# A change to a kernel

A Trainium2 kernel in Tile for eight cores. Each change is traced through the code before it is run; then its result is given, and at the end why.

## The inputs

From the reference program:

~~~python
kernel_name = 'mk_adj_resnorm_d1_adj_256_233329'
_drawn_inputs = setup_float32
def setup_float32(seed: int = 0):
    np.random.seed(seed)
    _w = jnp.asarray
    def _rec_inputs():
        import jax
        import jax.numpy as jnp
        _gk = jax.random.key(0)
        x = -0.0005207 + 1.001 * jax.random.normal(jax.random.fold_in(_gk, 1), (8, 2048, 256), jnp.float32)
        _a = jax.random.bernoulli(jax.random.fold_in(_gk, 2), 0.0078125, (8, 2048, 2048))
        _a = jnp.logical_or(_a, jnp.swapaxes(_a, -1, -2))
        _a = jnp.logical_or(_a, jnp.eye(2048, dtype=bool))
        _af = _a.astype(jnp.float32)
        _af = _af * jax.random.uniform(jax.random.fold_in(_gk, 3), (8, 2048, 2048), jnp.float32, 0.05, 1)
        adj = _af
        return x, adj
    x, adj = _rec_inputs()
    def _L0_gnn_setup():
        import math
        import jax, jax.numpy as jnp
        import numpy as np
        HIDDEN = 256
        HEADS = 8
        HEAD_DIM = HIDDEN // HEADS
        key = jax.random.key(0)
        ks = jax.random.split(key, 8)
        b, n = (2, 4096)
        node_state = jax.random.normal(ks[0], (b, n, HIDDEN), dtype=jnp.float32)
        adjacency = jax.random.uniform(ks[1], (b, n, n), dtype=jnp.float32)
        s = 1.0 / math.sqrt(HIDDEN)
        Wq = jax.random.uniform(ks[2], (HIDDEN, HIDDEN), jnp.float32, -s, s)
        Wk = jax.random.uniform(ks[3], (HIDDEN, HIDDEN), jnp.float32, -s, s)
        Wv = jax.random.uniform(ks[4], (HIDDEN, HIDDEN), jnp.float32, -s, s)
        Wo = jax.random.uniform(ks[5], (HIDDEN, HIDDEN), jnp.float32, -s, s)
        bo = jax.random.uniform(ks[6], (HIDDEN,), jnp.float32, -s, s)
        return {'node_state': node_state, 'adjacency': adjacency, 'Wq': Wq, 'Wk': Wk, 'Wv': Wv, 'Wo': Wo, 'bo': bo}
    _L0_gnn_all = _L0_gnn_setup()
    _L0_gnn_in = {k: v for k, v in _L0_gnn_all.items() if k in ('Wq', 'Wk', 'Wv', 'Wo', 'bo', )}
    del _L0_gnn_all
    return {
        "x": x,
        "adj": adj,
        "L0_gnn_Wq": _L0_gnn_in["Wq"],
        "L0_gnn_Wk": _L0_gnn_in["Wk"],
        "L0_gnn_Wv": _L0_gnn_in["Wv"],
        "L0_gnn_Wo": _L0_gnn_in["Wo"],
        "L0_gnn_bo": _L0_gnn_in["bo"],
    }
def setup_float32(seed=0):
    import zlib
    import numpy as np
    out = dict(_drawn_inputs(seed))
    spreads = {}
    factors = {}
    for name, (base, spread) in spreads.items():
        noise = np.random.default_rng([zlib.crc32(name.encode()), seed]).standard_normal(out[name].shape)
        drawn = base * np.exp(spread * noise) if base else spread * noise
        out[name] = jnp.asarray(drawn.astype(out[name].dtype))
    for name, factor in factors.items():
        out[name] = (out[name] * factor).astype(out[name].dtype)
    return out
def setup_inputs():
    return {k: jnp.asarray(v).astype(jnp.bfloat16) for k, v in setup_float32(0).items()}
~~~

## The kernel

This version passes the check below.

~~~python
from contextlib import ExitStack
import concourse.tile as tile
from concourse import bass, mybir
from concourse.masks import make_identity
F32 = mybir.dt.float32
BF16 = mybir.dt.bfloat16
ACTF = mybir.ActivationFunctionType
ALU = mybir.AluOpType
ENG = mybir.EngineType
N = 2048
D = 256
QB = 512
NCH = N // QB
NKB = 16
REC_LO, REC_HI = 2.0 ** -90, 2.0 ** 40
ADJ_HI = 2.0 ** 60
SCALE = 32.0 ** -0.5
GROUPS = [(0, 3), (3, 3), (6, 2)]
LAG = 4
LAG0 = 6
V_ACT = ()
EARLY = 16
SKIPS = ()
NG = 18
BLOCKS = [(0, 0, 4), (1, 0, 4), (2, 0, 4), (3, 0, 2), (3, 2, 1), (3, 3, 1)]
LAST = len(BLOCKS) - 1
def input_shard_spec():
    b = ("core_a", "core_b", "hbm")
    return {"x": (b, None, None), "adj": (b, None, None)}
def kernel(tc: tile.TileContext, ins: dict, outs: list) -> None:
    nc = tc.nc
    x, adj = ins["x"], ins["adj"]
    out = outs[0]
    with ExitStack() as es:
        const = es.enter_context(tc.sbuf_pool(name="const", bufs=1))
        ms = es.enter_context(ExitStack())
        adjp = ms.enter_context(tc.sbuf_pool(name="adjp", bufs=2))
        pp = ms.enter_context(tc.sbuf_pool(name="pp", bufs=10))
        small = ms.enter_context(tc.sbuf_pool(name="small", bufs=2))
        pools = {}
        ident = const.tile([128, 128], BF16, name="ident")
        make_identity(nc, ident[:])
        V1 = const.tile([128, NKB, 8, 33], BF16, name="V1")
        nc.gpsimd.memset(V1[:, :, :, 32:33], 1.0)
        onesrow = const.tile([128, QB], BF16, name="onesrow")
        nc.vector.memset(onesrow[:], 1.0)
        bomat = const.tile([128, D], BF16, name="bomat")
        nc.gpsimd.memset(bomat[:], 0.0)
        eps = const.tile([128, 1], F32, name="eps")
        nc.gpsimd.memset(eps[:], 1e-5)
        eps6 = const.tile([128, 1], F32, name="eps6")
        nc.gpsimd.memset(eps6[:], 1e-6)
        RECS = const.tile([128, 16, 8, 1], F32, name="RECS")
        amax = const.tile([128, NCH, 8], F32, name="amax")
        good = const.tile([128, NG], BF16, name="good")
        flag = const.tile([1, 2], mybir.dt.int32, name="flag")
        xn = const.tile([128, NCH, 4, D], BF16, name="xn")
        wn = {}
        adjn = {}
        def load_x(c, eng=None):
            (eng or nc.sync).dma_start(out=xn[:, c, :, :], in_=x[0, c * QB:(c + 1) * QB, :].rearrange("(p t) c -> p t c", t=4))
        def load_w(nm):
            wn[nm] = const.tile([128, 2, D], BF16, name="wn" + nm)
            nc.sync.dma_start(out=wn[nm][:], in_=ins["L0_gnn_" + nm].rearrange("(a p) c -> p a c", p=128))
        def load_adj(qc, cs=range(4)):
            src = adj[0, qc * QB:(qc + 1) * QB, :].rearrange("(p t) k -> p t k", t=4)
            for c in cs:
                adjn[qc, c] = adjp.tile([128, 4, QB], BF16, name="adjn%d" % c, tag="adjn%d" % c)
                nc.sync.dma_start(out=adjn[qc, c][:], in_=src[:, :, c * QB:(c + 1) * QB])
        load_x(0, nc.scalar)
        load_w("Wq")
        load_w("Wk")
        load_x(1)
        load_w("Wv")
        load_adj(0, [0])
        load_x(2)
        load_adj(0, [1])
        load_x(3)
        load_adj(0, [2, 3])
        load_w("Wo")
        nc.sync.dma_start(out=bomat[0:1, :], in_=ins["L0_gnn_bo"][None, :])
        load_adj(1)
        wT = {}
        xT = const.tile([128, 2, N], BF16, name="xT")
        QT = [const.tile([128, N], BF16, name="QT%d" % g) for g in range(2)]
        KT = [const.tile([128, N], BF16, name="KT%d" % g) for g in range(2)]
        QZ = const.tile([128, 2, N], BF16, name="QZ")
        nc.gpsimd.memset(QZ[:], 0.0)
        adjT = {}
        step = [0, False]
        def copy(eng, dst, src):
            if eng == "act":
                nc.scalar.copy(dst, src)
            else:
                nc.vector.tensor_copy(out=dst, in_=src)
        def mtile(shape, dt):
            if step[1]:
                return pools["acc"].tile(shape, dt, name="acc", tag="acc")
            return pools["misc"].tile(shape, dt, name="m", tag="m")
        def weight_T(nm, eng="dve", ps=None):
            wT[nm] = const.tile([128, 2, D], BF16, name="wT" + nm)
            ps = mtile([128, 2 * QB], BF16) if ps is None else ps
            for a in range(2):
                for c in range(2):
                    nc.tensor.transpose(ps[:, c * D + a * 128: c * D + (a + 1) * 128], wn[nm][:, a, c * 128:(c + 1) * 128], ident[:])
            copy(eng, wT[nm][:].rearrange("p c d -> p (c d)"), ps[:, 0:QB])
        def x_T(c, eng="dve", ps=None):
            ps = mtile([128, 2 * QB], BF16) if ps is None else ps
            for a in range(2):
                for t in range(4):
                    nc.tensor.transpose(ps[:, a * QB + t * 128:a * QB + (t + 1) * 128], xn[:, c, t, a * 128:(a + 1) * 128], ident[:])
            copy(eng, xT[:, :, c * QB:(c + 1) * QB], ps[:].rearrange("p (a q) -> p a q", a=2))
        def proj_T(dst, nm, g, c, eng="dve", ps=None):
            ps = mtile([128, QB], F32) if ps is None else ps
            for a in range(2):
                nc.tensor.matmul(ps[:], wT[nm][:, a, g * 128:(g + 1) * 128], xT[:, a, c * QB:(c + 1) * QB],
                                 start=a == 0, stop=a == 1)
            copy(eng, dst[g][:, c * QB:(c + 1) * QB], ps[:])
            if dst is QT and g == 1:
                for j in range(2):
                    o = 64 + 32 * j
                    nc.sync.dma_start(out=QZ[o:o + 32, j, c * QB:(c + 1) * QB], in_=QT[1][o:o + 32, c * QB:(c + 1) * QB])
        def proj_V(g, c, eng="dve"):
            h0, nh = GROUPS[g]
            M = 32 * nh
            ps = mtile([128, 4, M], F32)
            for t in range(4):
                for a in range(2):
                    nc.tensor.matmul(ps[:, t, :], xT[:, a, c * QB + t * 128: c * QB + (t + 1) * 128],
                                     wT["Wv"][:, a, h0 * 32:h0 * 32 + M], start=a == 0, stop=a == 1)
            a = (V1[:, c * 4:c * 4 + 4, h0:h0 + nh, 0:32], ps[:].rearrange("p t (h d) -> p t h d", h=nh))
            if eng == "act":
                later.setdefault((step[0] + 1, "act"), []).append((0, copy, (eng,) + a))
            else:
                copy(eng, *a)
        def adj_T(qc, kp):
            if kp == 0:
                adjT[qc] = adjp.tile([128, NKB, QB], BF16, name="adjT")
            ps = mtile([128, 2, QB], BF16)
            for i in range(2):
                kb = kp * 2 + i
                c, t = kb // 4, kb % 4
                for qt in range(4):
                    nc.tensor.transpose(ps[:, i, qt * 128:(qt + 1) * 128],
                                        adjn[qc, c][:, qt, t:QB:4], ident[:])
            nc.vector.tensor_scalar(out=adjT[qc][:, kp * 2:kp * 2 + 2, :], in0=ps[:], scalar1=1e-6, scalar2=None,
                                    op0=ALU.add, op1=ALU.max, accum_out=amax[:, qc, kp:kp + 1])
        def warm(n):
            ps = mtile([128, QB], F32)
            for _ in range(n):
                nc.tensor.matmul(ps[:], onesrow[:, 0:128], onesrow[:], start=True, stop=True)
        slots = []
        first = {}
        for b, (c, t0, nt) in enumerate(BLOCKS):
            R = 4 // nt
            for g in range(3):
                first[b, g] = len(slots)
                slots += [(b, g, kb) for kb in range(0, NKB, R)]
        NS = len(slots)
        stile, ptile = {}, {}
        accs = {}
        attn_sb = {}
        def scores(i):
            b, g, kb = slots[i]
            c, t0, nt = BLOCKS[b]
            R, W = 4 // nt, nt * 128
            h0, nh = GROUPS[g]
            q0 = c * QB + t0 * 128
            s = pools["s"].tile([128, nh, R, W], F32, name="s", tag="s")
            for r in range(R):
                if g == 2:
                    for j in range(nh):
                        nc.tensor.matmul(s[:, j, r, :], KT[1][:, (kb + r) * 128:(kb + r + 1) * 128],
                                         QZ[:, j, q0:q0 + W], start=True, stop=True)
                    continue
                for j in range(nh):
                    f, o = (h0 + j) // 4, 32 * ((h0 + j) % 4)
                    nc.tensor.matmul(s[:, j, r, :], KT[f][o:o + 32, (kb + r) * 128:(kb + r + 1) * 128],
                                     QT[f][o:o + 32, q0:q0 + W], start=True, stop=True, tile_position=(o, 0))
            stile[i] = s
        def exp(i):
            b, g, kb = slots[i]
            nt = BLOCKS[b][2]
            nh = GROUPS[g][1]
            st = stile.pop(i)
            if i == NS - 1:
                ptile[i] = [pp.tile([128, nh, 2, nt * 128], BF16, name="p", tag="p") for _ in range(2)]
                for n, p in enumerate(ptile[i]):
                    nc.scalar.activation(p[:], st[:, :, 2 * n:2 * n + 2, :], ACTF.Exp, scale=SCALE)
                return
            p = pp.tile([128, nh, 4 // nt, nt * 128], BF16, name="p", tag="p")
            nc.scalar.activation(p[:].rearrange("p h r w -> p (h r w)"), st[:].rearrange("p h r w -> p (h r w)"),
                                 ACTF.Exp, scale=SCALE)
            ptile[i] = [p]
        def mult(i):
            b, g, kb = slots[i]
            c, t0, nt = BLOCKS[b]
            R, W = 4 // nt, nt * 128
            nh = GROUPS[g][1]
            R //= len(ptile[i])
            for n, p in enumerate(ptile[i]):
                k0 = kb + n * R
                a = adjT[c][:, k0:k0 + R, t0 * 128:t0 * 128 + W].unsqueeze(1).to_broadcast([128, nh, R, W])
                nc.vector.tensor_tensor(out=p[:], in0=p[:], in1=a, op=ALU.mult)
        def pv(i):
            b, g, kb = slots[i]
            nt = BLOCKS[b][2]
            R = 4 // nt
            h0, nh = GROUPS[g]
            hs, nhs, a = group_heads(b, g)
            if kb == 0 and h0 == hs:
                accs[b, a] = pools["misc" if b == LAST and g == 2 else "acc"].tile(
                    [128, nt, nhs, 33], F32, name="acc", tag="m" if b == LAST and g == 2 else "acc")
            acc = accs[b, a]
            ps = ptile.pop(i)
            for r in range(R):
                p, rp = ps[r * len(ps) // R], r % (R // len(ps))
                for j in range(nh):
                    for qt in range(nt):
                        nc.tensor.matmul(acc[:, qt, h0 - hs + j, :], p[:, j, rp, qt * 128:(qt + 1) * 128], V1[:, kb + r, h0 + j, :],
                                         start=(kb + r == 0 and h0 == hs and j == 0 and qt == 0), stop=kb + r == NKB - 1,
                                         skip_group_check=True)
        def group_heads(b, g):
            if b == LAST:
                return GROUPS[2] + (2,) if g == 2 else (0, 6, 0)
            return (0, 8, 0) if BLOCKS[b][2] == 1 else GROUPS[g] + (g,)
        def group_rec(b, g):
            c, t0, nt = BLOCKS[b]
            h0, nh, a = group_heads(b, g)
            nc.vector.reciprocal(RECS[:, c * 4 + t0:c * 4 + t0 + nt, h0:h0 + nh, :], accs[b, a][:, :, :, 32:33])
        def group_out(b, g):
            c, t0, nt = BLOCKS[b]
            h0, nh, a = group_heads(b, g)
            acc = accs.pop((b, a))
            if h0 == 0:
                attn_sb[b] = small.tile([128, nt, 8, 32], BF16, name="attn", tag="attn")
            rec = RECS[:, c * 4 + t0:c * 4 + t0 + nt, h0:h0 + nh, :]
            nc.vector.tensor_tensor(out=attn_sb[b][:, :, h0:h0 + nh, :], in0=acc[:, :, :, 0:32],
                                    in1=rec.to_broadcast([128, nt, nh, 32]), op=ALU.mult)
        def check_adj():
            ok = small.tile([128, NCH * 8], F32, name="oka", tag="oka")
            nc.vector.tensor_scalar(out=ok[:], in0=amax[:].rearrange("p c k -> p (c k)"), scalar1=ADJ_HI, scalar2=None, op0=ALU.is_le)
            nc.vector.tensor_reduce(out=good[:, 17:18], in_=ok[:], axis=mybir.AxisListType.X, op=ALU.min)
        def check_recs(t0, t1):
            n = (t1 - t0) * 8
            r = RECS[:, t0:t1, :, :].rearrange("p t h o -> p (t h o)")
            ok = small.tile([128, n], F32, name="ok", tag="ok")
            nc.vector.tensor_scalar(out=ok[:], in0=r, scalar1=REC_HI, scalar2=None, op0=ALU.is_le)
            both = good[:, 0:16] if n == 16 else ok[:]
            nc.vector.scalar_tensor_tensor(out=both, in0=r, scalar=REC_LO, in1=ok[:], op0=ALU.is_ge, op1=ALU.mult)
            if n > 16:
                nc.vector.tensor_reduce(out=good[:, 16:17], in_=ok[:], axis=mybir.AxisListType.X, op=ALU.min)
        attnT, ysb, mvs, rstds = {}, {}, {}, {}
        def attn_T(b):
            nt = BLOCKS[b][2]
            ps = mtile([128, 2, nt * 128], BF16)
            for t in range(nt):
                for a in range(2):
                    nc.tensor.transpose(ps[:, a, t * 128:(t + 1) * 128],
                                        attn_sb[b][:, t, a * 4:(a + 1) * 4, :].rearrange("p h d -> p (h d)"), ident[:])
            attnT[b] = small.tile([128, 2, nt * 128], BF16, name="attnT", tag="attnT")
            nc.vector.tensor_copy(out=attnT[b][:], in_=ps[:])
        def y_part(b, ts):
            c, t0, nt = BLOCKS[b]
            if b not in mvs:
                mvs[b] = small.tile([128, nt, 2], F32, name="mv", tag="mv")
                ysb[b] = small.tile([128, nt, D], F32, name="ysb", tag="ysb")
            ps = mtile([128, len(ts), D], F32)
            for n, t in enumerate(ts):
                nc.tensor.matmul(ps[:, n, :], ident[:], xn[:, c, t0 + t, :], start=True, stop=False)
                nc.tensor.matmul(ps[:, n, :], onesrow[:, 0:128], bomat[:], start=False, stop=False)
                for g in range(2):
                    nc.tensor.matmul(ps[:, n, :], attnT[b][:, g, t * 128:(t + 1) * 128], wT["Wo"][:, g, :],
                                     start=False, stop=g == 1)
            nc.vector.tensor_copy(out=ysb[b][:, ts[0]:ts[-1] + 1, :], in_=ps[:])
        sts = {}
        def ln_stats(b, t):
            sts[b, t] = small.tile([128, 6], F32, name="st", tag="st")
            nc.vector.bn_stats(out=sts[b, t][:], in_=ysb[b][:, t, :])
        def ln_aggr(b, t):
            nc.vector.bn_aggr(out=mvs[b][:, t, :], in_=sts.pop((b, t))[:])
        def ln_rstd(b):
            nt = BLOCKS[b][2]
            lnv = small.tile([128, nt], F32, name="lnv", tag="lnv")
            rstds[b] = small.tile([128, nt], F32, name="rstd", tag="rstd")
            nc.scalar.activation(lnv[:], mvs[b][:, :, 1], ACTF.Ln, bias=eps[:])
            nc.scalar.activation(rstds[b][:], lnv[:], ACTF.Exp, scale=-0.5)
        ress = {}
        def ln_apply(b, t):
            c, t0, nt = BLOCKS[b]
            if b not in ress:
                ress[b] = small.tile([128, nt * D + NG * (b == len(BLOCKS) - 1)], BF16, name="res", tag="res")
            res = ress[b]
            if b < len(BLOCKS) - 1:
                nc.vector.tensor_scalar(out=res[:, t * D:(t + 1) * D], in0=ysb[b][:, t, :], scalar1=mvs[b][:, t, 0:1],
                                        scalar2=rstds[b][:, t:t + 1], op0=ALU.subtract, op1=ALU.mult)
            else:
                yc = pp.tile([128, D], F32, name="yc", tag="p")
                nc.vector.tensor_scalar(out=yc[:], in0=ysb[b][:, t, :], scalar1=mvs[b][:, t, 0:1], scalar2=None, op0=ALU.subtract)
                nc.vector.tensor_scalar(out=res[:, 0:D], in0=yc[:], scalar1=rstds[b][:, t:t + 1], scalar2=None, op0=ALU.mult)
            if t < nt - 1:
                return
            last = b == len(BLOCKS) - 1
            W = nt * D + NG * last
            ev = adjp.tile([128, 8, W], BF16, name="every", tag="every")
            parts = [slice(0, 64), slice(64, 128)] if last else [slice(0, 128)]
            with tc.collective(replica_groups=[list(range(8))], shared_outs=[ev[:]], sems=len(parts)) as cc:
                for ps, recv in zip(parts, cc.sems):
                    cc.remote_dma_broadcast_einops(ev[ps], res[ps], remote_sem=recv, repeat="R p f -> S p R f")
                for ps, recv in zip(parts, cc.sems):
                    cc.wait_inc(recv, 16, acquire=[ev[ps]])
            for h, ps in enumerate(parts):
                dst = out[:, c * QB:(c + 1) * QB, :].rearrange("r (p t) c -> p r t c", t=4)[ps]
                eng = nc.scalar if h else nc.sync
                if nt == 1:
                    eng.dma_start(out=dst[:, :, t0, :], in_=ev[ps, :, 0:D])
                else:
                    for r in range(8):
                        eng.dma_start(out=dst[:, r, t0:t0 + nt, :], in_=ev[:, r, :].rearrange("p (t c) -> p t c", t=nt))
            if last:
                nc.vector.tensor_reduce(out=flag[0:1, 0:1], in_=ev[0:1, :, D:D + NG], axis=mybir.AxisListType.XY, op=ALU.min)
        tasks = []
        later = {}
        def task(due, ready, cost, fn, *a):
            tasks.append([due, ready, len(tasks), cost, fn, a])
        for c in range(1, 4):
            if c > 1:
                task(4 * c - 4, 0, 650, x_T, c)
                task(4 * c - 3, 0, 650, proj_T, KT, "Wk", 0, c)
        def vtask(due, cost, g, c, on_act):
            task(due, 0, 0 if on_act else cost, proj_V, g, c, "act" if on_act else "dve")
        for c in range(4):
            vtask(4 * c + LAG0 - 1, 600, 0, c, c in V_ACT)
        for kp in range(1, 8):
            task(2 * kp, 0, 650, adj_T, 0, kp)
        f = first[0, 1]
        task(f - 4, 0, 650, proj_T, QT, "Wq", 1, 0)
        for c in range(4):
            task(f + 4 * c - 4, 0, 650, proj_T, KT, "Wk", 1, c)
            vtask(f + 4 * c + LAG - 2, 600, 1, c, False)
            vtask(first[0, 2] + 4 * c + LAG - 2, 450, 2, c, False)
        task(first[1, 0], 20, 480, weight_T, "Wo")
        for b in range(1, 4):
            c = BLOCKS[b][0]
            f = first[b, 0]
            for kp in range(8):
                R = 4 // BLOCKS[b][2]
                task(f + 2 * kp // R - 1, first[b - 1, 0] + LAG + 2, 610, adj_T, c, kp)
            for g in range(2):
                task(first[b, g] - 4, first[b - 1, 0] + LAG + 2, 610, proj_T, QT, "Wq", g, c)
        eng3 = {ENG.PE, ENG.Activation, ENG.DVE}
        with tc.manual_schedule(engines=eng3):
            nc.scalar.preload_act_table_set("natural_log_exp_and_others")
            with tc.psum_pool(name="pro", bufs=1) as pro:
                bank = {}
                for n in ("Wq", "xa", "xb", "Wk", "Qa", "Qb", "K", "K2"):
                    dt = F32 if n[0] in "QK" else BF16
                    bank[n] = pro.tile([128, QB if dt == F32 else 2 * QB], dt, name="pro_" + n)
                def fill(n):
                    for _ in range(n):
                        nc.tensor.matmul(bank["K2"][:], onesrow[:, 0:128], onesrow[:], start=True, stop=True)
                def proj_cols(dst, nm, n, c0, c1, eng):
                    ps = bank[n]
                    for a in range(2):
                        nc.tensor.matmul(ps[:, 0:c1 - c0], wT[nm][:, a, 0:128], xT[:, a, c0:c1], start=a == 0, stop=a == 1)
                    copy(eng, dst[0][:, c0:c1], ps[:, 0:c1 - c0])
                fill(4)
                weight_T("Wq", "act", bank["Wq"])
                for a in range(2):
                    for t in range(4):
                        nc.tensor.transpose(bank["x" + "ab"[a]][:, t * 128:(t + 1) * 128], xn[:, 0, t, a * 128:(a + 1) * 128], ident[:])
                    copy("dve", xT[:, a, 0:QB], bank["x" + "ab"[a]][:, 0:QB])
                weight_T("Wk", "act", bank["Wk"])
                proj_cols(QT, "Wq", "Qa", 0, 256, "dve")
                proj_cols(QT, "Wq", "Qb", 256, 512, "act")
                proj_cols(KT, "Wk", "K", 0, 128, "act")
                proj_cols(KT, "Wk", "K2", 128, 512, "dve")
                x_T(1, "dve", bank["Wk"])
            pools["s"] = ms.enter_context(tc.tile_pool(name="sps", bufs=2, space=bass.MemoryType.PSUM, reuse_waits="tile"))
            pools["acc"] = ms.enter_context(tc.tile_pool(name="acc", bufs=1, space=bass.MemoryType.PSUM, reuse_waits="tile"))
            pools["misc"] = ms.enter_context(tc.tile_pool(name="misc", bufs=1, space=bass.MemoryType.PSUM, reuse_waits="tile"))
            scores(0)
            adj_T(0, 0)
            step[1] = True
            weight_T("Wv")
            step[1] = False
            scores(1)
            proj_T(KT, "Wk", 0, 1)
            aT = None
            def tail_T(a):
                ps = pools["s"].tile([128, 128], BF16, name="s", tag="s")
                nc.tensor.transpose(ps[:], attn_sb[LAST][:, 0, a * 4:(a + 1) * 4, :].rearrange("p h d -> p (h d)"), ident[:])
                return ps
            npv = nm = 0
            lag = [{0: (LAG0, LAG0, LAG0), 5: (LAG, 3, 2)}.get(b, (LAG,) * 3)[g] for b, g, kb in slots]
            credit = 0
            short = [any(g == 2 for b, g, kb in slots[i + 1:i + (3 if slots[i][1] == 1 else 2)]) for i in range(NS)] + [False] * (LAG + 2)
            avail = [0]
            for v in short:
                avail.append(avail[-1] + (not v))
            def work(i):
                nonlocal credit
                did = 0
                while True:
                    ready = sorted(t for t in tasks if t[1] <= i)
                    if not ready:
                        break
                    press = any(avail[max(t[0], i)] - avail[i] < m + 1 for m, t in enumerate(ready))
                    if not press and short[i]:
                        break
                    if did and ready[0][0] > i:
                        break
                    if not did and not press and credit < ready[0][3] and i >= EARLY or did == 2:
                        break
                    step[1] = did == 1 and i <= LAG0 - 2
                    t = ready[0]
                    tasks.remove(t)
                    t[4](*t[5])
                    credit -= t[3]
                    did += 1
                    step[1] = False
                    if t[4] in (attn_T, y_part):
                        b = t[5][0]
                        nt = BLOCKS[b][2]
                        h = 0
                        if t[4] is y_part:
                            ts = t[5][1]
                            h = ts[-1] + 1
                            for u in ts:
                                later.setdefault((i + 1 + u - ts[0], "pre"), []).append((335, ln_stats, (b, u)))
                                later.setdefault((i + 1 + u - ts[0], "dve"), []).append((75, ln_aggr, (b, u)))
                        if h < nt:
                            task(i + (12 if b < 2 else 1), i + (2 if b < 2 else 1), 300, y_part, b, list(range(nt))[h:h + 1])
                        else:
                            q = i + (4 if b < 4 else 3)
                            later.setdefault((q, "act"), []).append((0, ln_rstd, (b,)))
                            for u in range(nt):
                                later.setdefault((q + (b < 4) + u, "dve"), []).append((340, ln_apply, (b, u)))
                return did
            later[first[4, 0], "dve"] = [(200, check_adj, ())]
            later[first[LAST, 0] - 3, "dve"] = [(400, check_recs, (0, 14))]
            for i in range(NS + LAG + 2):
                step[0] = i
                if i < NS:
                    exp(i)
                    credit = min(max(credit, -800) + (462 if GROUPS[slots[i][1]][1] == 3 else 150), 1000)
                for cost, fn, a in later.pop((i, "act"), []):
                    fn(*a)
                if i + 2 < NS:
                    scores(i + 2)
                for cost, fn, a in later.pop((i, "pre"), []):
                    fn(*a)
                    credit -= cost
                if i < EARLY:
                    did = work(i)
                    if i < LAG0 and did < 2:
                        step[1] = True
                        warm(2)
                        step[1] = False
                n = i + 1 - len([v for v in SKIPS if v[0] <= i < v[1]])
                while nm < min(n, NS):
                    mult(nm)
                    nm += 1
                for cost, fn, a in later.pop((i, "dve"), []):
                    fn(*a)
                    credit -= cost
                if i >= EARLY:
                    did = work(i)
                n = 0
                while npv < NS and n < 2 + (npv >= first[4, 0]):
                    k = npv
                    b, g, kb = slots[k]
                    nt = BLOCKS[b][2]
                    if i < k + lag[k] or nm <= k or kb == 0 and not (nt == 1 and g) and (accs or n == 0 and k > 0 and i == k + lag[k] and i < NS):
                        break
                    pv(k)
                    npv += 1
                    n += 1
                    c, t0, nt = BLOCKS[b]
                    if kb == NKB - 4 // nt and sum(group_heads(b, g)[:2]) == sum(GROUPS[g]):
                        e = i + 1
                        later.setdefault((e, "dve" if b == LAST else "pre"), []).append((40 * nt, group_rec, (b, g)))
                        later.setdefault((e, "dve"), []).append((125 * nt, group_out, (b, g)))
                        if g == 2 and b < len(BLOCKS) - 1:
                            task(e + (12 if b < 2 else 1), e + (2 if b < 2 else 1), 150 * nt, attn_T, b)
                        break
                if i == NS + 1:
                    aT = [pp.tile([128, 128], BF16, name="aT", tag="p") for a in range(2)]
                    ps0 = tail_T(0)
                    y = pools["acc"].tile([128, 1, D], F32, name="acc", tag="acc")
                    nc.tensor.matmul(y[:, 0, :], ident[:], xn[:, BLOCKS[LAST][0], BLOCKS[LAST][1], :], start=True, stop=False)
                    nc.tensor.matmul(y[:, 0, :], onesrow[:, 0:128], bomat[:], start=False, stop=False)
                for qc, f in ((2, first[1, 0] - 2), (3, first[2, 0] - 2)):
                    if i == f:
                        load_adj(qc)
                if not did and i < NS and not short[i] and i < NS - 2:
                    warm(2)
            assert not tasks and not later, (tasks, later)
            b = len(BLOCKS) - 1
            ps1 = tail_T(1)
            nc.vector.tensor_copy(out=aT[0][:], in_=ps0[:])
            nc.tensor.matmul(y[:, 0, :], aT[0][:], wT["Wo"][:, 0, :], start=False, stop=False)
            nc.vector.tensor_copy(out=aT[1][:], in_=ps1[:])
            check_recs(14, 16)
            nc.tensor.matmul(y[:, 0, :], aT[1][:], wT["Wo"][:, 1, :], start=False, stop=True)
            ysb[b] = y
            mvs[b] = small.tile([128, 1, 2], F32, name="mv", tag="mv")
            cnt = pools["misc"].tile([128, NG], F32, name="m", tag="m")
            nc.tensor.matmul(cnt[:], onesrow[:, 0:128], good[:], start=True, stop=True)
            ln_stats(b, 0)
            ress[b] = small.tile([128, D + NG], BF16, name="res", tag="res")
            nc.vector.tensor_copy(out=ress[b][:, D:D + NG], in_=cnt[:])
            ln_aggr(b, 0)
            ln_rstd(b)
            ln_apply(b, 0)
        safe = nc.values_load(flag[0:1, 0:1], min_val=0, max_val=128)
        ms.close()
        with tc.If(safe < 128):
            true_max(tc, nc, const, adj, out, dict(QT=QT, KT=KT, V1=V1, wTo=wT["Wo"], xn=xn, ident=ident,
                                                   onesrow=onesrow, bomat=bomat, eps=eps, eps6=eps6))
def true_max(tc, nc, const, adj, out, T):
    QT, KT, V1, xn, ident = T["QT"], T["KT"], T["V1"], T["xn"], T["ident"]
    with ExitStack() as es:
        big = es.enter_context(tc.sbuf_pool(name="tm_big", bufs=1))
        sb = es.enter_context(tc.sbuf_pool(name="tm_sb", bufs=2))
        ps_s = es.enter_context(tc.psum_pool(name="tm_s", bufs=1))
        ps_t = es.enter_context(tc.psum_pool(name="tm_t", bufs=2))
        ps_a = es.enter_context(tc.psum_pool(name="tm_a", bufs=1))
        fin = big.tile([128, NCH, 4 * D], BF16, name="fin")
        fin_t = fin[:].rearrange("p c (t d) -> p (c t) d", t=4)
        xn_t = xn[:].rearrange("p c t d -> p (c t) d")
        adj_c = adj[0].rearrange("(c p t) k -> c t p k", c=NCH, t=4)
        dram = es.enter_context(tc.tile_pool(name="tm_dram", bufs=1, space=bass.MemoryType.DRAM))
        qd = dram.tile([D, N], BF16, name="qd")
        kd = dram.tile([D, N], BF16, name="kd")
        for f in range(2):
            nc.sync.dma_start(out=qd[f * 128:(f + 1) * 128, :], in_=QT[f][:])
            nc.sync.dma_start(out=kd[f * 128:(f + 1) * 128, :], in_=KT[f][:])
        with tc.For_i(0, NKB) as i:
            adj_i = adj_c[bass.ds(i // 4, 1), bass.ds(i % 4, 1), :, :].rearrange("c t p k -> p (c t k)")
            an = sb.tile([128, N], BF16, name="an")
            nc.sync.dma_start(out=an[:], in_=adj_i)
            la = sb.tile([128, N], F32, name="la")
            nc.scalar.activation(la[:].rearrange("p (c t q) -> p c t q", c=4, t=4),
                                 an[:].rearrange("p (c q t) -> p c t q", c=4, t=4), ACTF.Ln, bias=T["eps6"][:])
            at = sb.tile([128, 8, 32], BF16, name="at")
            with tc.For_i(0, 8) as h:
                qh = sb.tile([32, 128], BF16, name="qh")
                kh = sb.tile([32, N], BF16, name="kh")
                vh = sb.tile([128, NKB, 33], BF16, name="vh")
                nc.sync.dma_start(out=qh[:], in_=qd[bass.ds(h * 32, 32), bass.ds(i * 128, 128)])
                nc.sync.dma_start(out=kh[:], in_=kd[bass.ds(h * 32, 32), :])
                nc.vector.tensor_copy(out=vh[:], in_=V1[:, :, bass.ds(h, 1), :].rearrange("p k o d -> p k (o d)"))
                s = ps_s.tile([128, N], F32, name="s")
                for n in range(4):
                    nc.tensor.matmul(s[:, n * QB:(n + 1) * QB], qh[:], kh[:, n * QB:(n + 1) * QB],
                                     start=True, stop=True, tile_position=(0, 0))
                z = sb.tile([128, N], F32, name="z")
                nc.vector.scalar_tensor_tensor(out=z[:], in0=s[:], scalar=SCALE, in1=la[:], op0=ALU.mult, op1=ALU.add)
                mx = sb.tile([128, 2], F32, name="mx")
                nc.vector.tensor_reduce(out=mx[:, 0:1], in_=z[:], axis=mybir.AxisListType.X, op=ALU.max)
                nc.vector.tensor_scalar(out=mx[:, 1:2], in0=mx[:, 0:1], scalar1=-1.0, scalar2=None, op0=ALU.mult)
                p = sb.tile([128, N], BF16, name="p")
                nc.scalar.activation(p[:], z[:], ACTF.Exp, bias=mx[:, 1:2])
                pT = sb.tile([128, NKB, 128], BF16, name="pT")
                for half in range(2):
                    tp = ps_t.tile([128, 8, 128], BF16, name="tp")
                    for k in range(8):
                        kb = half * 8 + k
                        nc.tensor.transpose(tp[:, k, :], p[:, kb * 128:(kb + 1) * 128], ident[:])
                    nc.vector.tensor_copy(out=pT[:, half * 8:half * 8 + 8, :], in_=tp[:])
                acc = ps_a.tile([128, 33], F32, name="acc")
                for kb in range(NKB):
                    nc.tensor.matmul(acc[:], pT[:, kb, :], vh[:, kb, :], start=kb == 0, stop=kb == NKB - 1)
                rec = sb.tile([128, 1], F32, name="rec")
                nc.vector.reciprocal(rec[:], acc[:, 32:33])
                nc.vector.tensor_scalar(out=at[:, bass.ds(h, 1), :].rearrange("p o d -> p (o d)"), in0=acc[:, 0:32], scalar1=rec[:], scalar2=None, op0=ALU.mult)
            tp = ps_t.tile([128, 2, 128], BF16, name="tp")
            aT = sb.tile([128, 2, 128], BF16, name="aT")
            for a in range(2):
                nc.tensor.transpose(tp[:, a, :], at[:, a * 4:(a + 1) * 4, :].rearrange("p h d -> p (h d)"), ident[:])
            nc.vector.tensor_copy(out=aT[:], in_=tp[:])
            xr = sb.tile([128, D], BF16, name="xr")
            nc.vector.tensor_copy(out=xr[:], in_=xn_t[:, bass.ds(i, 1), :].rearrange("p o c -> p (o c)"))
            y = ps_a.tile([128, D], F32, name="y")
            for g in range(2):
                nc.tensor.matmul(y[:], aT[:, g, :], T["wTo"][:, g, :], start=g == 0, stop=False)
            nc.tensor.matmul(y[:], ident[:], xr[:], start=False, stop=False)
            nc.tensor.matmul(y[:], T["onesrow"][:, 0:128], T["bomat"][:], start=False, stop=True)
            st = sb.tile([128, 6], F32, name="st")
            mv = sb.tile([128, 2], F32, name="mv")
            nc.vector.bn_stats(out=st[:], in_=y[:])
            nc.vector.bn_aggr(out=mv[:], in_=st[:])
            rs = sb.tile([128, 2], F32, name="rs")
            nc.scalar.activation(rs[:, 0:1], mv[:, 1:2], ACTF.Ln, bias=T["eps"][:])
            nc.scalar.activation(rs[:, 1:2], rs[:, 0:1], ACTF.Exp, scale=-0.5)
            nc.vector.tensor_scalar(out=fin_t[:, bass.ds(i, 1), :].rearrange("p o c -> p (o c)"), in0=y[:],
                                    scalar1=mv[:, 0:1], scalar2=rs[:, 1:2], op0=ALU.subtract, op1=ALU.mult)
        for c in range(NCH):
            ev = big.tile([128, 8, 4 * D], BF16, name="tm_ev%d" % c)
            with tc.collective(replica_groups=[list(range(8))], shared_outs=[ev[:]], sems=1) as cc:
                (recv,) = cc.sems
                cc.remote_dma_broadcast_einops(ev[:], fin[:, c, :], remote_sem=recv, repeat="R p f -> S p R f")
                cc.wait_inc(recv, 16, acquire=[ev[:]])
            for r in range(8):
                nc.sync.dma_start(out=out[r, c * QB:(c + 1) * QB, :].rearrange("(p t) c -> p t c", t=4),
                                  in_=ev[:, r, :].rearrange("p (t c) -> p t c", t=4))
~~~

## The check

Each version is built for the chip and then run in the instruction-level simulator with its race detector on. The run must end, and the outputs must be finite and agree with the reference within bounds. A version can fail by a data race, a semaphore race, a deadlock, NaN or inf, wrong values, a read of memory that it has not written, or a refusal by the build. The simulator fills memory that was never written with NaN and refuses most reads of bytes that still belong to an earlier tile. Tile gives a tile its slot at its first write; tiles of one tag take their slots in the order in which the code first writes them, while other ready work may be reordered; a deadlock over slots is found when the kernel is built.

## Change 1, to the kernel above

~~~diff
--- before.py
+++ after.py
@@ -18,8 +18,8 @@
 GROUPS = [(0, 3), (3, 3), (6, 2)]
 LAG = 4
 LAG0 = 6
-V_ACT = ()
-EARLY = 16
+V_ACT = (1, 2)
+EARLY = 10
 SKIPS = ()
 NG = 18
 BLOCKS = [(0, 0, 4), (1, 0, 4), (2, 0, 4), (3, 0, 2), (3, 2, 1), (3, 3, 1)]
@@ -332,11 +332,11 @@
         for c in range(4):
             vtask(4 * c + LAG0 - 1, 600, 0, c, c in V_ACT)
         for kp in range(1, 8):
-            task(2 * kp, 0, 650, adj_T, 0, kp)
+            task(2 * kp + sum(u <= 2 * kp + n for n, (u, v) in enumerate(SKIPS)), 0, 650, adj_T, 0, kp)
         f = first[0, 1]
         task(f - 4, 0, 650, proj_T, QT, "Wq", 1, 0)
         for c in range(4):
-            task(f + 4 * c - 4, 0, 650, proj_T, KT, "Wk", 1, c)
+            task(f + 4 * c - (4 if c == 0 else 4), 0, 650, proj_T, KT, "Wk", 1, c)
             vtask(f + 4 * c + LAG - 2, 600, 1, c, False)
             vtask(first[0, 2] + 4 * c + LAG - 2, 450, 2, c, False)
         task(first[1, 0], 20, 480, weight_T, "Wo")
@@ -392,7 +392,7 @@
                 nc.tensor.transpose(ps[:], attn_sb[LAST][:, 0, a * 4:(a + 1) * 4, :].rearrange("p h d -> p (h d)"), ident[:])
                 return ps
             npv = nm = 0
-            lag = [{0: (LAG0, LAG0, LAG0), 5: (LAG, 3, 2)}.get(b, (LAG,) * 3)[g] for b, g, kb in slots]
+            lag = [{0: (LAG0,LAG,LAG), 5: (LAG, 3, 2)}.get(b, (LAG,) * 3)[g] for b, g, kb in slots]
             credit = 0
             short = [any(g == 2 for b, g, kb in slots[i + 1:i + (3 if slots[i][1] == 1 else 2)]) for i in range(NS)] + [False] * (LAG + 2)
             avail = [0]
@@ -455,7 +455,7 @@
                     did = work(i)
                     if i < LAG0 and did < 2:
                         step[1] = True
-                        warm(2)
+                        warm(1)
                         step[1] = False
                 n = i + 1 - len([v for v in SKIPS if v[0] <= i < v[1]])
                 while nm < min(n, NS):
~~~

### Trace

1. The diff, hunk by hunk.
   - Constants: `V_ACT = (1, 2)` and `EARLY = 10`. The first sends two V evacuations (PSUM tag `m` to `V1`) to ScalarE one step later. The second moves `work(i)` after `mult` from step 10 instead of 16.
   - `adj_T` due gains a sum over `SKIPS`.
   - The `KT` group 1 due is rewritten as `(4 if c == 0 else 4)`.
   - `lag` for block 0 becomes (6, 4, 4), which touches `pv`, `accs` and the `p` tiles.
   - `warm(2)` becomes `warm(1)` in early steps, in tag `acc`.

2. Two edits are neutral. `SKIPS = ()` makes the sum 0, so the `adj_T` dues stay 2, 4, 6, 8, 10, 12, 14. Both arms of the conditional give 4.

3. `warm(1)`: each call still allocates its tile and issues one matmul with `start=True, stop=True`. Nothing reads the result, so one fewer changes no data.

4. `V_ACT`: does the ScalarE copy come before its reader, and can the single `m` slot lock? `proj_V` queues the copy at `(step[0] + 1, "act")`. V c=1 is due 9 and c=2 due 13. `pv(4)` comes at 4+6=10 and `pv(8)` at 14, both after the "act" stage of the same step. If a later PE task waits for slot `m`, ScalarE needs only `exp(i+1)`, whose scores PE issued at step i-1, then the copy. No cycle closes. Actual run steps follow in step 6. A copy from PSUM to bf16 SBUF is legal on ScalarE.

5. Lag 4 in groups 1 and 2: `pv(15)` issues at 21, `group_out` pops the accumulator at 22, and `pv(16)` and `pv(17)` issue at 22. `pv(20)` follows at 24, against V group 1 c=1 due 22. `pv(31)` issues at 35; at 36 the test `i == k + lag[k]` (32+4) breaks, so `pv(32)` starts at 37. V group 2 c=1 is due 38 and `pv(36)` comes at 40. Ten `p` slots cover these distances.

6. `EARLY = 10`: do block 0's `adj_T` tasks still come before their multiplies? Sorted dues are: adj1 2; xT2 4, adj2 4; KT2 5, V0 5; adj3 6; xT3 8, adj4 8; KT3 9, V1 9; adj5 10; adj6 12, QT1 12, KT1_0 12; V2 13; adj7 14. Under 10, each step runs one task. A second needs a due no later than i, because of `if did and ready[0][0] > i: break`. `short[i]` is false here, as no group 2 slot is near.
   - Step 0 adj1, 1 xT2, 2 adj2, 3 KT2, 4 V0.
   - Step 5 adj3, 6 xT3, 7 adj4, 8 KT3, 9 V1.
   After V1 at step 9 the head is adj5 with due 10 > 9, so the loop breaks. `press` cannot override that break.

7. Step 10: `if i < EARLY` is false, so no work runs before the multiplies. `n = i + 1` is 11, and `while nm < min(n, NS)` emits `mult(10)`. It reads `adjT[c][:, k0:k0 + R, ...]` with c=0, k0=10, R=1. Who wrote row 10? `adj_T(0, 5)` writes rows `kp * 2:kp * 2 + 2`, that is 10 and 11, and it has not run. Only rows 0 to 9 are written (kp 0 directly, kp 1 to 4 at steps 0, 2, 5, 7). It runs in `work(10)`, after `mult(10)` in code order on the same engine. The dependency is then a write after a read, so Tile does not move the write forward. With `EARLY = 16`, work came first at every due up to 14, so due 2kp was enough. Later blocks carry `- 1` in their due; block 0 does not.

8. Are the bytes perhaps another tile's? `adjT[0]` is the first tile of tag `adjT` in pool `adjp`, opened beside the other long-lived pools with no earlier pool closed in SBUF. Row 10 therefore holds memory that was never written, which the simulator fills with NaN. The bad `p` would next enter `pv(10)` and the accumulator.

9. Remaining steps: adj6 is pulled to step 11, since QT1 behind it raises `press` (1 < 2), so `mult(12)` is covered. Step 12 runs QT1 and KT1_0, in time for `scores(16)` at step 14. Step 13 runs V2 alone, because adj7 is due 14 > 13; its copy at 14 precedes `pv(8)`. `mult(14)` at step 14 then precedes adj7, and row 14 is also read unwritten. Scores are safe: KT3 at step 8 precedes `scores(12)` at step 10.

10. Weighing: the V copies, lags, warm-ups and neutral rewrites close. The `EARLY` move makes `mult(10)` read `adjT[0]` row 10 before any writer, fixed by code order on every schedule, and `mult(14)` repeats it. NaN in the accumulator is only the consequence. The forecast is a failure by a read of never-written memory.

Verdict before the run: it reads memory that it has not written, or goes out of bounds (chance of passing: 3 in 100).

### Result

The version read memory that it had not written, or went out of bounds.

~~~text
concourse.bass_interp.WorkerFailure: Worker process crashed during simulation: 1 (exit code 1), 2 (exit code 1), 3 (exit code 1), 4 (exit code 1), 5 (exit code 1), 6 (exit code 1), 7 (exit code 1), 8 (exit code 1)
Worker 1 raised RuntimeError: Attempt to read data for sbuf tensor adjT_237 (id: 37) accessed memory that's uninitialized
(The other workers' errors are in this exception's `raised`, and on stderr.)
~~~

## Trying a fix

Step 7 of the trace already found this fault. The tensor `adjT_237` in the message is block 0's `adjT[0]`: `mult(10)` reads row 10 before `adj_T(0, 5)` writes it. Block 0's later dues must precede the step of their multiply, kp 7 included.

~~~diff
--- before.py
+++ after.py
@@ -333,5 +333,5 @@
             vtask(4 * c + LAG0 - 1, 600, 0, c, c in V_ACT)
         for kp in range(1, 8):
-            task(2 * kp + sum(u <= 2 * kp + n for n, (u, v) in enumerate(SKIPS)), 0, 650, adj_T, 0, kp)
+            task(2 * kp - 2 * (2 * kp >= EARLY) + sum(u <= 2 * kp + n for n, (u, v) in enumerate(SKIPS)), 0, 650, adj_T, 0, kp)
         f = first[0, 1]
         task(f - 4, 0, 650, proj_T, QT, "Wq", 1, 0)
~~~

Dues 8, 10 and 12 place kp 5, 6 and 7 at steps 8, 10 and 11, before `mult(10)`, `mult(12)` and `mult(14)`. KT3 moves to step 9, ahead of `scores(12)` at step 10, and V1 follows it there, with its ScalarE copy at step 10 before `pv(4)`. No task takes the `m` slot between V1 and its copy. The spare credit may pull later projections earlier, which their readers allow. A second fault hidden by the first remains a small risk. Chance of passing: 88 in 100.

The patched version passed the check.

The run confirms that block 0's `adj_T` writes now come before their multiplies in the simulator; the patched version was not run on a chip. The patch cures the fault and keeps `EARLY = 10`. It moves KT3 one step later, behind `adj_T(0, 5)`. The cause says the later dues "must precede" their multiply's step; for kp 6 the due 12 already sufficed, since `press` pulled that task to step 11.

## Why change 1 failed

Tile takes a dependency from the order in which the code emits two accesses, so a write emitted after the read of its bytes is only a write after a read. In the passing kernel, `EARLY = 16` kept `work(i)` ahead of `mult` for every block 0 due up to 14, which made a due of `2 * kp` early enough.

A chip would be harmed too (not run): `p` would be multiplied by whatever those SBUF bytes held.

The trace in hindsight. The forecast was right. Steps 6 and 7 decided it, and both hold: `work(9)` breaks on due 10, and `work(10)` comes after the multiply. The result settles the question of step 8, whether the bytes were unwritten or another tile's: uninitialized. The patched version passes with the V copies, lags and single warm-up unchanged, which supports steps 3 to 5 in the simulator, though no run tested those hunks alone. Step 5's "Ten `p` slots cover these distances" was stated without a count.

To carry over. When a change moves a work queue from before a consumer to after it within a step, recompute each producer's due against the consumer's step; here a due equal to the consuming step can become one step too late.
